# A change to a kernel

A Trainium2 kernel in Tile for eight cores. Each change is traced through the code before it is run; then its result is given, and at the end why.

## The inputs

From the reference program:

~~~python
kernel_name = 'mk_audio_tower_d1_tok_audfeat768_r4_4eade9'
~~~

The reference program's inputs, by name, type and shape, before any split over the cores:

~~~text
x: bfloat16 [128, 125, 192]
L0_tok_gamma: bfloat16 [192]
L0_tok_beta: bfloat16 [192]
L0_tok_w: bfloat16 [192]
L0_tok_b: bfloat16 [1]
L0_attn_w_qkv: bfloat16 [192, 2304]
L0_attn_w_out: bfloat16 [768, 192]
L0_attn_b_out: bfloat16 [192]
L0_ffn_shared_gate: bfloat16 [192, 384]
L0_ffn_shared_up: bfloat16 [192, 384]
L0_ffn_shared_down: bfloat16 [384, 192]
L0_ffn_routed_gate: bfloat16 [3, 192, 384]
L0_ffn_routed_up: bfloat16 [3, 192, 384]
L0_ffn_routed_down: bfloat16 [3, 384, 192]
L0_ffn_router_w: bfloat16 [192, 3]
L0_ffn_routing_bias: bfloat16 [3]
~~~

## The kernel

This version passes the check below. Parts that the changes do not touch are left out, as marked.

~~~python
import numpy as np
import ml_dtypes
from contextlib import ExitStack
import concourse.bass as bass
import concourse.tile as tile
from concourse import mybir
BF = mybir.dt.bfloat16
F32 = mybir.dt.float32
I32 = mybir.dt.int32
ACT = mybir.ActivationFunctionType
ALU = mybir.AluOpType
AX = mybir.AxisListType
ET = mybir.EngineType
NB, NT, KP, D = 16, 125, 87, 192
H, DH, E, I = 12, 64, 3, 384
HP = H // 2
INNER = H * DH
BS = [4, 4, 4, 4]
NG = len(BS)
OB = [sum(BS[:g]) for g in range(NG)]
MB = max(BS)
PM = 116
PL, PR = 2 * KP, 145
PAIR = (2, 3)
def gt(g):
    return BS[g] * KP
def nch(g):
    return -(-gt(g) // PM)
def cn(g):
    return -(-gt(g) // nch(g))
def c0(g, c):
    return min(c * cn(g), gt(g) - cn(g))
EPS = 1e-5
BIG = 1e26
TAB = "exp_and_others"
TAB1 = "silu_and_others"
TAB0 = "natural_log_exp_and_others"
def input_shard_spec():
    return {"x": (("core_a", "core_b", "hbm"), None, None)}
def kernel(tc, ins, outs):
# ... lines 41 to 49 left out
    with ExitStack() as es:
        cp = es.enter_context(tc.sbuf_pool(name="const", bufs=1))
        wk = es.enter_context(tc.sbuf_pool(name="work", bufs=2))
        pp = es.enter_context(tc.psum_pool(name="ps", bufs=8))
        es.enter_context(tc.manual_schedule(engines={ET.PE, ET.Activation, ET.DVE, ET.Pool}))
        TT = nc.vector.tensor_tensor
        STT = nc.vector.scalar_tensor_tensor
        TS = nc.vector.tensor_scalar
        MM = nc.tensor.matmul
        def ps(dtype=F32):
            return pp.tile([128, 512 if dtype == F32 else 1024], dtype, name="bank", tag="bank")
        dma = nc.sync.dma_start
        cb = cp.tile([128, 128 + KP], BF, name="cb")
        tri = cp.tile([128, NT], F32, name="tri")
        x_sb = cp.tile([128, NB, D], BF, name="x_sb")
        gb = cp.tile([128, 2, D], BF, name="gb")
        xv = x[:, :, :].rearrange("b n d -> n b d")
        def load_x(g):
            dma(out=x_sb[:NT, OB[g]:OB[g] + BS[g], :], in_=xv[:, OB[g]:OB[g] + BS[g], :])
        for b0, b1 in ((0, 1), (1, 2), (2, BS[0])):
            dma(out=x_sb[:NT, b0:b1, :], in_=xv[:, b0:b1, :])
        dma(out=gb[:, 0, :], in_=ins["L0_tok_gamma"][:].partition_broadcast(128))
        dma(out=gb[:, 1, :], in_=ins["L0_tok_w"][:].partition_broadcast(128))
        dma(out=cb[:, :], in_=cb_d[:, :])
        dma(out=tri[:, :], in_=tri_d[:, :])
        load_x(1)
        wqkv = cp.tile([128, 2, 3 * INNER], BF, name="wqkv")
        dma(out=wqkv[:, 0, :], in_=ins["L0_attn_w_qkv"][0:128, :])
        dma(out=wqkv[64:128, 1, :], in_=ins["L0_attn_w_qkv"][128:192, :])
        load_x(2)
        load_x(3)
        ident = cb[:, 0:128]
        iota = cb[:, 128:128 + KP]
        idf = cp.tile([128, 128], F32, name="idf")
        dma(out=x_sb[NT:NT + 1, :, :], in_=ins["L0_attn_b_out"][:].partition_broadcast(NB).unsqueeze(0))
        wo = cp.tile([128, HP, D], BF, name="wo")
        dma(out=wo[:, :, :], in_=ins["L0_attn_w_out"][:, :].rearrange("(a p) d -> p a d", p=128))
        rw = cp.tile([128, 3, E], BF, name="rw")
        rwd = ins["L0_ffn_router_w"]
        dma(out=rw[:, 0, :], in_=rwd[0:128, :])
        dma(out=rw[0:64, 1, :], in_=rwd[128:192, :])
        dma(out=rw[64:128, 1, :], in_=rwd[0:64, :])
        dma(out=rw[:, 2, :], in_=rwd[64:192, :])
        rb = cp.tile([128, E], BF, name="rb")
        dma(out=rb[:, :], in_=ins["L0_ffn_routing_bias"][:].partition_broadcast(128))
        wgu = cp.tile([128, 2, 2, 4, I], BF, name="wgu")
        for j, nm in enumerate(("gate", "up")):
            s = ins["L0_ffn_shared_" + nm]
            r = ins["L0_ffn_routed_" + nm]
            dma(out=wgu[:, 0, j, 0, :], in_=s[0:128, :])
            dma(out=wgu[0:64, 1, j, 0, :], in_=s[128:192, :])
            dma(out=wgu[:, 0, j, 1:4, :], in_=r[:, 0:128, :].rearrange("e k i -> k e i"))
            dma(out=wgu[0:64, 1, j, 1:4, :], in_=r[:, 128:192, :].rearrange("e k i -> k e i"))
        wd = cp.tile([128, 4, 3, D], BF, name="wd")
        dma(out=wd[:, 0, :, :], in_=ins["L0_ffn_shared_down"][:, :].rearrange("(a p) d -> p a d", p=128))
        dma(out=wd[:, 1:4, :, :].rearrange("p e a d -> p (e a) d"),
            in_=ins["L0_ffn_routed_down"][:, :, :].rearrange("e (a p) d -> p (e a) d", p=128))
        ones = cp.tile([128, 1], BF, name="ones")
        P = cp.tile([128, NB, PL + KP + PR], BF, name="P")
        V1 = [cp.tile([128, MB, H, DH + 1], BF, name=f"V{i}") for i in range(2)]
        zz = cp.tile([128, NB, H], F32, name="zz")
        am = cp.tile([128, 4], F32, name="am")
        fl = cp.tile([128, 1], F32, name="fl")
        epst = cp.tile([128, 1], F32, name="epst")
        nc.gpsimd.memset(epst[:, :], EPS)
        mhalf = cp.tile([128, MB], F32, name="mhalf")
        einv = cp.tile([128, nch(NG - 1) * E], F32, name="einv")
        nmr = cp.tile([128, NB], F32, name="nmr")
        nc.gpsimd.memset(mhalf[:, :], -0.5)
        nc.gpsimd.memset(P[96:128, 0:BS[0], PL:PL + KP], 1.0)
        nc.vector.memset(wqkv[0:64, 1, :], 0.0)
        nc.vector.memset(V1[0][:, :, :, DH:], 1.0)
        warm = cp.tile([128, 512], BF, name="warm")
        nc.vector.memset(warm[:, :], 0.0)
        nc.gpsimd.memset(P[96:128, OB[1]:OB[2], PL:PL + KP], 1.0)
        nc.gpsimd.memset(V1[1][:, :, :, DH:], 1.0)
        nc.gpsimd.memset(ones[:, :], 1.0)
        nc.gpsimd.memset(fl[:, :], 0.0)
        nc.gpsimd.memset(P[:, 0:OB[1], PL + KP:], 0.0)
        nc.gpsimd.memset(P[96:128, OB[2]:, PL:PL + KP], 1.0)
        nc.gpsimd.tensor_copy(out=idf[:, :], in_=ident)
        def fills():
            nc.gpsimd.memset(einv[:, :], float(np.exp(-1.0)))
            nc.gpsimd.memset(P[:, :, 0:PL], 0.0)
            nc.gpsimd.memset(P[:, OB[1]:, PL + KP:], 0.0)
            nc.gpsimd.memset(wgu[64:128, 1, :, :, :].bitcast(F32), 0.0)
        nc.scalar.preload_act_table_set(TAB0)
        gw = cp.tile([128, D], F32, name="gw")
        junk = cp.tile([128, 2, D], F32, name="junk")
        gsum = cp.tile([128, 1], F32, name="gsum")
        xn = cp.tile([128, NB, D], BF, name="xn")
        rank = cp.tile([128, NB], F32, name="rank")
        sc = cp.tile([128, NB], F32, name="sc")
        rstd = cp.tile([128, NB], F32, name="rstd")
        mv = cp.tile([128, NB, 2], F32, name="mv")
        G = [dict() for _ in range(NG)]
        MC = max(nch(g) for g in range(NG))
        def rsqrt(o, var, tmp):
            nc.gpsimd.tensor_scalar(out=tmp, in0=var, scalar1=EPS, scalar2=None, op0=ALU.add)
            nc.gpsimd.tensor_tensor(out=o, in0=tmp, in1=mhalf[:o.shape[0], 0:o.shape[1]], op=ALU.pow)
        ticks = [0]
        due = {}
        def defer(d, f):
            due.setdefault(ticks[0] + d, []).append(f)
        def run(fs):
            for f in fs:
                ticks[0] += 1
                for q in due.pop(ticks[0], []):
                    q()
                f()
        def chain(fs, first=1, per=1):
            for i, f in enumerate(fs):
                defer(first + i // per, f)
        def flush():
            while due:
                ticks[0] += 1
                for q in due.pop(ticks[0], []):
                    q()
        def sel_a(g, per=1):
# ... lines 169 to 172 left out
            dot = wk.tile([128, MB], F32, name="dot")
            st = wk.tile([128, MB, 6], F32, name="st")
            t = wk.tile([128, 5, MB], F32, name="tsm")
            ib = wk.tile([128, MB], I32, name="ib")
            mean, var = mv[:n, gs, 0], mv[:n, gs, 1]
            y, y2, a, u, v = (t[:n, i, 0:nb] for i in range(5))
            def bn(i):
                nc.vector.bn_stats(out=st[:n, i, :], in_=x_sb[:n, bs[i], :])
            def ag(i):
                nc.vector.bn_aggr(out=mv[:n, bs[i], :], in_=st[:n, i, :])
            def dt(i):
                STT(out=junk[:n, i % 2], in0=x_sb[:n, bs[i], :], scalar=-1.0, in1=gw[:n], op0=ALU.mult, op1=ALU.mult,
                    accum_out=dot[:n, i:i + 1])
            def acts():
                nc.scalar.activation(out=v, in_=var, func=ACT.Ln, bias=epst[:n, 0:1])
                nc.scalar.activation(out=y, in_=v, func=ACT.Exp, scale=-0.5)
            def sq():
                TT(out=y2, in0=y, in1=y, op=ALU.mult)
            def vy():
                STT(out=a, in0=var, scalar=EPS, in1=y2, op0=ALU.add, op1=ALU.mult)
            def wf():
                TS(out=a, in0=a, scalar1=-0.5, scalar2=1.5, op0=ALU.mult, op1=ALU.add)
            def yw():
                TT(out=y, in0=y, in1=a, op=ALU.mult)
            def shift():
                TS(out=ib[:n, 0:nb], in0=v.bitcast(I32), scalar1=1, scalar2=None, op0=ALU.arith_shift_right)
            def magic():
                TS(out=y.bitcast(I32), in0=ib[:n, 0:nb], scalar1=-1, scalar2=0x5f375a86, op0=ALU.mult, op1=ALU.add)
            def ve():
                TS(out=v, in0=var, scalar1=EPS, scalar2=None, op0=ALU.add)
            def cen():
                STT(out=u, in0=mean, scalar=gsum[:n, 0:1], in1=dot[:n, 0:nb], op0=ALU.mult, op1=ALU.add)
            def rs():
                TT(out=rstd[:n, gs], in0=y, in1=a, op=ALU.mult)
            def nm():
                STT(out=nmr[:n, gs], in0=mean, scalar=-1.0, in1=rstd[:n, gs], op0=ALU.mult, op1=ALU.mult)
            def sc1():
                TT(out=sc[:n, gs], in0=u, in1=rstd[:n, gs], op=ALU.mult)
            def norm():
                for b in bs:
                    if g == 0:
                        nc.scalar.activation(out=xn[:n, b, :], in_=x_sb[:n, b, :], func=ACT.Identity,
                                             scale=rstd[:n, b:b + 1], bias=nmr[:n, b:b + 1])
                    else:
                        nc.gpsimd.tensor_scalar(out=xn[:n, b, :], in0=x_sb[:n, b, :], scalar1=rstd[:n, b:b + 1],
                                                scalar2=nmr[:n, b:b + 1], op0=ALU.mult, op1=ALU.add)
            def weights():
                STT(out=gw[:], in0=gb[:, 0, :], scalar=-1.0, in1=gb[:, 1, :], op0=ALU.mult, op1=ALU.mult, accum_out=gsum[:])
            def both(*f):
                return lambda: [q() for q in f]
            B = lambda i: (lambda: bn(i))
            A = lambda i: (lambda: ag(i))
            T = lambda i: (lambda: dt(i))
# ... lines 226 to 238 left out
        def sel_b(g):
            bs = range(OB[g], OB[g] + BS[g])
            n = NT
            if g == 0:
                sr = [ps() for _ in bs]
                row = lambda i: sr[i][:n, 0:n]
            else:
                sr = [ps() for _ in range(-(-BS[g] // 4))]
                row = lambda i: sr[i // 4][:n, (i % 4) * n:(i % 4 + 1) * n]
            for i, b in enumerate(bs):
                nc.tensor.transpose(row(i), in_=sc[:n, b:b + 1].to_broadcast([n, n]), identity=idf[:n, :n])
            jk = wk.tile([128, 2, NT], BF, name="jk")
            def rk(b, i):
                STT(out=jk[:n, i % 2], in0=row(i), scalar=sc[:n, b:b + 1], in1=tri[:n],
                    op0=ALU.subtract, op1=ALU.is_gt, accum_out=rank[:n, b:b + 1])
            def oh(b):
                TS(out=P[:n, b, PL:PL + KP], in0=iota[:n], scalar1=rank[:n, b:b + 1], scalar2=None, op0=ALU.is_equal)
            for i, b in enumerate(bs):
                rk(b, i)
                if i > 0:
                    oh(b - 1)
            oh(bs[-1])
        def sel_c(g):
            n = NT
            T = gt(g)
            G[g]["xnT"] = xnT = wk.tile([128, 2, MB * KP], BF, name="xnT")
            for k in range(2):
                gx = ps()
                for i in range(BS[g]):
                    b = OB[g] + i
                    MM(gx[:, i * KP:(i + 1) * KP], lhsT=xn[:n, b, k * 64:k * 64 + 128], rhs=P[:n, b, PL:PL + KP],
                       start=True, stop=True)
                if k == 0 or g > 0:
                    nc.scalar.copy(out=xnT[:, k, 0:T], in_=gx[:, 0:T])
                else:
                    nc.vector.tensor_copy(out=xnT[:, k, 0:T], in_=gx[:, 0:T])
        def alloc_qkv(g):
            G[g]["qT"] = wk.tile([128, HP, MB * KP], BF, name="qT")
            G[g]["kT"] = wk.tile([128, HP, MB * KP], BF, name="kT")
            G[g]["oT"] = wk.tile([128, HP, MB * KP], BF, name="oT", bufs=3)
        def qk_unit(g, p):
            xnT = G[g]["xnT"]
            T = gt(g)
            for j in range(2):
                t = ps()
                e0 = j * INNER + p * 128
                for k in range(2):
                    MM(t[:, 0:T], lhsT=wqkv[:, k, e0:e0 + 128], rhs=xnT[:, k, 0:T], start=(k == 0), stop=(k == 1))
                if j == 0:
                    nc.scalar.copy(out=G[g]["qT"][:, p, 0:T], in_=t[:, 0:T])
                else:
                    (nc.scalar.copy if p % 2 else nc.vector.tensor_copy)(out=G[g]["kT"][:, p, 0:T], in_=t[:, 0:T])
        def v_unit(g, b):
            xnT = G[g]["xnT"]
            bs = slice(b * KP, (b + 1) * KP)
            for j in range(2):
                t = ps()
                e0 = 2 * INNER + j * 384
                for k in range(2):
                    MM(t[:KP, 0:384], lhsT=xnT[:, k, bs], rhs=wqkv[:, k, e0:e0 + 384], start=(k == 0), stop=(k == 1))
                nc.scalar.copy(out=V1[g % 2][:KP, b, j * 6:(j + 1) * 6, 0:DH],
                               in_=t[:KP, 0:384].rearrange("p (h d) -> p h d", h=6))
        def qkv_units(g):
            alloc_qkv(g)
            return [lambda p=p: qk_unit(g, p) for p in range(HP)] + [lambda b=b: v_unit(g, b) for b in range(BS[g])]
        def at_r(g, u, mx=False):
            qT, kT = G[g]["qT"], G[g]["kT"]
            b, hf = divmod(u, 2)
            bs = slice(b * KP, (b + 1) * KP)
            w = 3 * KP
            def scores(T, a, bb, start):
                for j in range(3):
                    for par in range(2):
                        r = slice(par * 64, par * 64 + 64)
                        MM(T[par][:KP, j * KP:(j + 1) * KP], lhsT=a[r, hf * 3 + j, bs], rhs=bb[r, hf * 3 + j, bs],
                           start=start, stop=True, skip_group_check=not start)
            if mx:
                S = [ps(), ps()]
                scores(S, qT, kT, True)
                nm = wk.tile([128, 2, 3], BF, name="nm", bufs=1)
                for par in range(2):
                    nc.vector.tensor_reduce(out=nm[:KP, par], in_=S[par][:KP, 0:w].rearrange("p (j m) -> p j m", j=3),
                                            axis=AX.X, op=ALU.max, negate=True)
            T = [ps(), ps()]
            if mx:
                for par in range(2):
                    for j in range(3):
                        MM(T[par][:KP, j * KP:(j + 1) * KP], lhsT=nm[:KP, par, j:j + 1].to_broadcast([KP, KP]),
                           rhs=ident[:KP, :KP], start=(j == 0), stop=False, skip_group_check=True)
            scores(T, kT, qT, not mx)
            at = wk.tile([128, 2, w], BF, name="at", bufs=4)
            for par in range(2):
                nc.scalar.activation(out=at[:KP, par, :], in_=T[par][:KP, 0:w], func=ACT.Exp, scale=DH ** -0.5)
            G[g]["at", u] = at
        def at_c(g, u):
            at = G[g]["at", u]
            b, hf = divmod(u, 2)
            O = ps()
            for j in range(3):
                for par in range(2):
                    i = 2 * j + par
                    MM(O[:KP, i * (DH + 1):(i + 1) * (DH + 1)], lhsT=at[:KP, par, j * KP:(j + 1) * KP],
                       rhs=V1[g % 2][:KP, b, hf * 6 + i, :], start=True, stop=True)
            if hf == 0:
                G[g]["o", b] = wk.tile([128, H, DH], BF, name="o", bufs=3)
            Ov = O[:KP, 0:6 * (DH + 1)].rearrange("p (h d) -> p h d", h=6)
            hs = slice(hf * 6, hf * 6 + 6)
            z = zz[:KP, OB[g] + b, hs]
            nc.vector.reciprocal(out=z, in_=Ov[:, :, DH])
            ob = G[g]["o", b]
            defer(1, lambda: TT(out=ob[:KP, hs, :], in0=Ov[:, :, 0:DH], in1=z.unsqueeze(2).to_broadcast([KP, 6, DH]), op=ALU.mult))
        def at_x(g, b):
            o = G[g]["o", b]
            tp = ps(BF)
            for p in range(HP):
                nc.tensor.transpose(tp[:, p * 88:p * 88 + KP], in_=o[:KP, 2 * p:2 * p + 2, :].rearrange("p h d -> p (h d)"),
                                    identity=ident[:KP, :KP])
            nc.scalar.copy(out=G[g]["oT"][:, :, b * KP:(b + 1) * KP], in_=tp[:, 0:HP * 88].rearrange("p (a n) -> p a n", a=HP)[:, :, 0:KP])
        def alloc_ffn(g):
            G[g]["h"] = wk.tile([128, MC, D], F32, name="h", bufs=3)
            G[g]["hn"] = wk.tile([128, MC, 2 * D], BF, name="hn")
            G[g]["hnT"] = wk.tile([128, 3, MB * KP], BF, name="hnT")
            G[g]["lp"] = None
        def wout(g, c):
            n = cn(g)
            hp = ps()
            hs = hp[:n, 0:D]
            if g in PAIR and c < 2:
                bl = list(range((2 * n - 1) // KP + 1))
                pl = lambda b: P[:NT + 1, OB[g] + b, PL - b * KP + c:PL - b * KP + c + 2 * (n - 1) + 1:2]
                ol = lambda p: G[g]["oT"][:, p, c:c + 2 * (n - 1) + 1:2]
            else:
                t0 = c0(g, c)
                bl = list(range(t0 // KP, (t0 + n - 1) // KP + 1))
                pl = lambda b: P[:NT + 1, OB[g] + b, PL + t0 - b * KP:PL + t0 - b * KP + n]
                ol = lambda p: G[g]["oT"][:, p, t0:t0 + n]
            for i, b in enumerate(bl):
                MM(hs, lhsT=pl(b), rhs=x_sb[:NT + 1, OB[g] + b, :], start=(i == 0), stop=False)
            for p in range(HP):
                MM(hs, lhsT=ol(p), rhs=wo[:, p, :], start=False, stop=(p == HP - 1))
            st = wk.tile([128, 6], F32, name="st2")
            nc.vector.bn_stats(out=st[:n, :], in_=hs)
            nc.scalar.copy(out=G[g]["h"][:n, c, :], in_=hs)
            m2 = wk.tile([128, 4], F32, name="m2", bufs=4)
            def stat():
                nc.vector.bn_aggr(out=m2[:n, 0:2], in_=st[:n, :])
                rsqrt(m2[:n, 2:3], m2[:n, 1:2], m2[:n, 3:4])
                if g == NG - 1:
                    nc.gpsimd.tensor_scalar(out=m2[:n, 3:4], in0=m2[:n, 0:1], scalar1=m2[:n, 2:3], scalar2=-1.0,
                                            op0=ALU.mult, op1=ALU.mult)
            G[g]["m2", c] = m2
            if g == NG - 1:
                stat()
                chain([lambda: None, lambda: None, lambda: ln_a(g, c), lambda: ln_b(g, c)])
            else:
                chain([stat, lambda: None, lambda: None, lambda: ln_a(g, c), lambda: ln_b(g, c)])
        def ln_a(g, c):
            n = cn(g)
            h, m2 = G[g]["h"], G[g]["m2", c]
            hf = wk.tile([128, D], F32, name="hf", bufs=3)
            outs2 = [hf[:n, :], G[g]["hn"][:n, c, 0:D]]
            if g == NG - 1:
                nc.scalar.activation(out=outs2.pop(0), in_=h[:n, c, :], func=ACT.Identity, scale=m2[:n, 2:3], bias=m2[:n, 3:4])
            for o in outs2:
                TS(out=o, in0=h[:n, c, :], scalar1=m2[:n, 0:1], scalar2=m2[:n, 2:3], op0=ALU.subtract, op1=ALU.mult)
            G[g]["hf", c] = hf
        def ln_b(g, c):
            n = cn(g)
            hn, hf = G[g]["hn"], G[g]["hf", c]
            (nc.vector if g == NG - 1 else nc.gpsimd).tensor_tensor(out=hn[:n, c, D:], in0=hf[:n], in1=hn[:n, c, 0:D], op=ALU.subtract)
        def tr(g, c):
            n = cn(g)
            hn, hnT = G[g]["hn"], G[g]["hnT"]
            tp = ps(BF)
            for k in range(3):
                nc.tensor.transpose(tp[:, k * PM:k * PM + n], in_=hn[:n, c, k * 128:(k + 1) * 128], identity=ident[:n, :n])
            nc.scalar.copy(out=hnT[:, :, c0(g, c):c0(g, c) + n], in_=tp[:, 0:3 * PM].rearrange("p (k n) -> p k n", k=3)[:, :, 0:n])
        def router(g):
            n = cn(g)
            NCH = nch(g)
            hnT = G[g]["hnT"]
            lp = ps()
            for c in range(NCH):
                for k in range(3):
                    MM(lp[:n, c * E:(c + 1) * E], lhsT=hnT[:, k, c0(g, c):c0(g, c) + n], rhs=rw[:, k, :],
                       start=(k == 0), stop=(k == 2))
            r = wk.tile([128, 4, MC, E], F32, name="r")[:, :, 0:NCH, :]
            m = wk.tile([128, 2, MC, 1], F32, name="m")[:, :, 0:NCH, :]
            TT(out=r[:n, 0], in0=lp[:n, 0:NCH * E].rearrange("p (c e) -> p c e", c=NCH),
               in1=rb[:n].unsqueeze(1).to_broadcast([n, NCH, E]), op=ALU.add)
            if g == NG - 1:
                nc.gpsimd.tensor_tensor(out=r[:n, 1], in0=einv[:n].rearrange("p (c e) -> p c e", c=NCH), in1=r[:n, 0], op=ALU.pow)
            else:
                nc.scalar.activation(out=r[:n, 1], in_=r[:n, 0], func=ACT.Exp, scale=-1.0)
            G[g]["cw"] = cw = wk.tile([128, MC, E], F32, name="cw")[:, 0:NCH, :]
            kp = r[:n, 2]
            chain([
                lambda: TS(out=r[:n, 1], in0=r[:n, 1], scalar1=1.0, scalar2=None, op0=ALU.add),
                lambda: nc.vector.reciprocal(out=r[:n, 0], in_=r[:n, 1]),
                lambda: nc.vector.tensor_reduce(out=m[:n, 0], in_=r[:n, 0], axis=AX.X, op=ALU.min),
                lambda: TT(out=r[:n, 1], in0=r[:n, 0], in1=m[:n, 0].to_broadcast([n, NCH, E]), op=ALU.not_equal),
                lambda: TT(out=m[:n, 1], in0=r[:n, 1, :, 1:2], in1=r[:n, 1, :, 2:3], op=ALU.mult),
                lambda: (TS(out=kp[:, :, 0:1], in0=m[:n, 1], scalar1=-1.0, scalar2=1.0, op0=ALU.mult, op1=ALU.add),
                         STT(out=kp[:, :, 1:2], in0=m[:n, 1], scalar=1.0, in1=r[:n, 1, :, 2:3], op0=ALU.add, op1=ALU.subtract),
                         nc.vector.tensor_copy(out=kp[:, :, 2:3], in_=r[:n, 1, :, 2:3])),
                lambda: TT(out=r[:n, 1], in0=kp, in1=r[:n, 0], op=ALU.mult),
                lambda: nc.vector.tensor_reduce(out=m[:n, 0], in_=r[:n, 1], axis=AX.X, op=ALU.add),
                lambda: nc.vector.reciprocal(out=m[:n, 1], in_=m[:n, 0]),
                lambda: TS(out=r[:n, 3], in0=r[:n, 1], scalar1=(1.0 if g == NG - 1 else 0.5), scalar2=None, op0=ALU.mult),
                lambda: TT(out=cw[:n], in0=r[:n, 3], in1=m[:n, 1].to_broadcast([n, NCH, E]), op=ALU.mult)], first=3 if g == NG - 1 else 1, per=3 if g == NG - 1 else 1)
        def gu_units(g):
            G[g]["hT"] = hT = wk.tile([128, 4, 3, MB * KP], BF, name="hT")
            T = gt(g)
            hnT = G[g]["hnT"]
            def unit(e, it):
                q = []
                for j in range(2):
                    q.append(ps())
                    for k in range(2):
                        MM(q[j][:, 0:T], lhsT=wgu[:, k, j, e, it * 128:(it + 1) * 128], rhs=hnT[:, k, 0:T],
                           start=(k == 0), stop=(k == 1))
                th = wk.tile([128, 4 * PM], F32, name="th", bufs=3)
                sg = wk.tile([128, 4 * PM], BF, name="sg", bufs=3)
                nc.scalar.activation(out=th[:, 0:T], in_=q[0][:, 0:T], func=ACT.Tanh, scale=0.5)
                if g == NG - 1:
                    pool = 2 if it == 0 and e < 3 else 1
                else:
                    pool = (0, 2, 1)[it] if e == 3 else (0, 2, 2)[it]
                if g == NG - 2 and 3 * e + it >= 7:
                    pool = min(pool, 1)
                if pool:
                    us = wk.tile([128, 4 * PM], BF, name="us", bufs=3)
                    nc.scalar.copy(out=us[:, 0:T], in_=q[1][:, 0:T])
                def fin():
                    if pool == 2:
                        nc.gpsimd.tensor_tensor(out=hT[:, e, it, 0:T], in0=us[:, 0:T], in1=sg[:, 0:T], op=ALU.mult)
                    elif pool:
                        TT(out=hT[:, e, it, 0:T], in0=us[:, 0:T], in1=sg[:, 0:T], op=ALU.mult)
                    else:
                        TT(out=hT[:, e, it, 0:T], in0=q[1][:, 0:T], in1=sg[:, 0:T], op=ALU.mult)
                defer(1, lambda: STT(out=sg[:, 0:T], in0=th[:, 0:T], scalar=1.0, in1=q[0][:, 0:T], op0=ALU.add, op1=ALU.mult))
                defer(2, fin)
            return [lambda e=e, it=it: unit(e, it) for e in range(4) for it in range(3)]
        def dn_units(g):
            hT, h, cw = G[g]["hT"], G[g]["h"], G[g]["cw"]
            n = cn(g)
            if g in PAIR:
                ys = cm[0].ys[g]
                yo = lambda c: ys[c // 2][:n, c % 2 * D:c % 2 * D + D]
            else:
                y = wk.tile([128, MC, D + 2], BF, name="y")
                yo = lambda c: y[:n, c, 0:D]
            def unit(c):
                dn = [ps(), ps()]
                for e in range(4):
                    for it in range(3):
                        MM(dn[e // 2][:n, (e % 2) * D:(e % 2 + 1) * D], lhsT=hT[:, e, it, c0(g, c):c0(g, c) + n],
                           rhs=wd[:, e, it, :], start=(it == 0), stop=(it == 2))
                a = wk.tile([128, D], F32, name="a", bufs=4)
                def acc(e):
                    STT(out=(yo(c) if e == 3 else a[:n]), in0=dn[e // 2][:n, (e % 2) * D:(e % 2 + 1) * D],
                        scalar=(cw[:n, c, e - 1:e] if e else 0.5), in1=(a[:n] if e else h[:n, c, :]),
                        op0=ALU.mult, op1=ALU.add)
                acc(0)
                for e in range(1, 4):
                    defer(e, lambda e=e: acc(e))
            us = [lambda c=c: unit(c) for c in range(nch(g))]
            return us if g in PAIR else us + [lambda: defer(4, lambda: send(g, y))]
        ov = out[:, :, :].rearrange("b k d -> (b k) d").rearrange("(r t) d -> t r d", r=8)
        def store(g, c, ev):
            s = c * cn(g) - c0(g, c)
            t0 = OB[g] * KP + c0(g, c)
            dma(out=ov[t0 + s:t0 + cn(g)], in_=ev[s:cn(g), :, 0:D])
        def send(g, y):
            ev = [wk.tile([128, 8, D + 2], BF, name=f"ev{c}", bufs=1) for c in range(nch(g))]
# ... lines 514 to 521 left out
            def rest():
                cc.wait_inc(recv, inc, acquire=[e[:cn(g), :, 0:D] for e in ev])
                es2.close()
                for c in range(nch(g)):
                    store(g, c, ev[c])
            defer(8, rest)
        class Comm:
            def __init__(self, gs):
                self.gs = gs
                self.ys = {g: [wk.tile([128, 2 * D + 2], BF, name="yp0"), wk.tile([128, D], BF, name="yp1")] for g in gs}
                self.ev = {g: [wk.tile([128, 8, 2 * D + 2], BF, name="evp0"), wk.tile([64, 8, 2 * D], BF, name="evp1")] for g in gs}
                self.n = cn(gs[0])
                self.stack = ExitStack()
                self.inc = {}
            def part(self, g, i):
                n = self.n
                return self.ev[g][0][:n, :, 0:self.width(g)] if i == 0 else self.ev[g][1][:n // 2]
            def width(self, g):
                return 2 * D + 2 * (g == NG - 1)
            def enter(self):
                self.cc = self.stack.enter_context(tc.collective(
                    replica_groups=[list(range(8))], shared_outs=[self.part(g, i) for g in self.gs for i in range(2)],
                    sems=2 * len(self.gs)))
            def sem(self, g, i):
                return self.cc.sems[2 * self.gs.index(g) + i]
            def send(self, g, i):
                n = self.n
                y, ev = self.ys[g][i], self.ev[g][i]
                if i == 0:
                    ops = [(self.part(g, 0), y[:n, 0:self.width(g)])]
                else:
                    ops = [(ev[:n // 2, :, c * D:(c + 1) * D], y[c:n:2, :]) for c in range(2)]
                self.inc[g, i] = sum(self.cc.remote_dma_broadcast_einops(o, a, remote_sem=self.sem(g, i), repeat="R p f -> S p R f")
                                     for o, a in ops)
            def recv(self, g, i):
                n = self.n
                self.cc.wait_inc(self.sem(g, i), self.inc[g, i], acquire=[self.part(g, i)])
                if (g, i) == (self.gs[-1], 1):
                    self.stack.close()
                t0 = OB[g] * KP + 2 * n * i
                w = 2 * n if i == 0 else n
                o = out[:, :, :].rearrange("b k d -> (b k) d").rearrange("(r t) d -> r t d", r=8)
                dma(out=o[:, t0:t0 + w, :].rearrange("r (p c) d -> p r (c d)", c=2),
                    in_=self.ev[g][0][:n, :, 0:2 * D] if i == 0 else self.ev[g][1][:n // 2])
            def steps(self, g):
                return [lambda: self.send(g, 0), lambda: self.send(g, 1), lambda: self.recv(g, 0), lambda: self.recv(g, 1)]
        cm = [None]
        def finish(g):
            h, hnT = G[g]["h"], G[g]["hnT"]
            n = cn(g)
            W = [2 * n, n]
            hf = wk.tile([128, 4, 3, MB * KP], BF, name="hT")[:, :, :, :].rearrange("p e i t -> p (e i t)")
            hx = [hf[:, 0:24 * n].rearrange("p (f t) -> p f t", f=12), hf[:, 24 * n:36 * n].rearrange("p (f t) -> p f t", f=12)]
            ys = cm[0].ys[g]
            a = [wk.tile([128, D], F32, name=f"al{c}", bufs=1) for c in range(3)]
            op = {}
            def glu(i, f0, nf, copy):
# ... lines 579 to 587 left out
                sg = wk.tile([128, 4 * PM], BF, name="sg", bufs=3)[:, 0:w]
                nc.scalar.activation(out=sg, in_=q[0][:, 0:w], func=ACT.Silu)
                if copy:
                    us = wk.tile([128, 4 * PM], BF, name="us", bufs=3)[:, 0:w]
# ... lines 592 to 596 left out
            def down(e, c, its=(0, 1, 2), pool=False):
# ... lines 598 to 606 left out
                if pool:
                    t = wk.tile([128, D], F32, name="td", bufs=4)
                    nc.scalar.activation(out=t[:n], in_=dn[:n, 0:D], func=ACT.Copy, scale=w)
                    defer(1, lambda: nc.gpsimd.tensor_tensor(out=o, in0=t[:n], in1=r, op=ALU.add))
                else:
                    STT(out=o, in0=dn[:n, 0:D], scalar=w, in1=r, op0=ALU.mult, op1=ALU.add)
            def flag():
                zf = zz[:KP].rearrange("p b h -> p (b h)")
                nc.vector.tensor_reduce(out=am[:KP, 0:1], in_=zf, axis=AX.X, op=ALU.max)
                nc.vector.tensor_reduce(out=am[:KP, 1:2], in_=zf, axis=AX.X, op=ALU.min)
                chain([lambda: (TS(out=am[:KP, 2:3], in0=am[:KP, 0:1], scalar1=BIG, scalar2=None, op0=ALU.is_lt),
                                TS(out=am[:KP, 3:4], in0=am[:KP, 1:2], scalar1=1.0 / BIG, scalar2=None, op0=ALU.is_gt)),
                       lambda: TT(out=am[:KP, 2:3], in0=am[:KP, 2:3], in1=am[:KP, 3:4], op=ALU.mult),
                       lambda: TS(out=fl[:KP], in0=am[:KP, 2:3], scalar1=-1.0, scalar2=1.0, op0=ALU.mult, op1=ALU.add),
                       lambda: nc.vector.tensor_copy(out=ys[0][:PM, 2 * D:], in_=fl[:PM].to_broadcast([PM, 2]))])
            A = [lambda f=f: glu(0, 2 * f, 2, f != 5) for f in range(6)]
            B = [lambda e=e: glu(1, 3 * e, 3, e < 2) for e in range(4)]
            dA = [[lambda e=e, c=c: down(e, c, pool=e == 0) for c in range(2)] for e in range(4)]
            dB = [lambda e=e: down(e, 2, pool=False) for e in range(3)]
            dB += [lambda: down(3, 2, (0, 1)), lambda: down(3, 2, (2,))]
            return A, B, dA, dB, flag
        def att(g, mx=False):
            nu = 2 * BS[g]
            def step(u):
                if u % 2 == 1 and u >= 3:
                    at_x(g, u // 2 - 1)
                if u == 6 and g not in PAIR:
                    wout(g, 0)
                at_c(g, u)
                if u + 2 < nu:
                    at_r(g, u + 2, mx)
            return [lambda u=u: step(u) for u in range(nu)]
        def post(g):
            ws = [lambda c=c: wout(g, c) for c in range(nch(g))]
            return ws[:g in PAIR] + [lambda: at_x(g, BS[g] - 1)] + ws[1:] + [lambda c=c: tr(g, c) for c in range(nch(g))] + [lambda: router(g)]
        def merge(a, b, ins=(), at=()):
            na, nb = len(a), len(b)
            r = []
            i = k = 0
            for j in range(nb + 1):
                while k < len(ins) and at[k] <= j:
                    r.append(ins[k])
                    k += 1
                while i < na and (2 * i + 1) * nb <= 2 * j * na:
                    r.append(a[i])
                    i += 1
                if j < nb:
                    r.append(b[j])
            return r + a[i:] + list(ins[k:])
        wp = ps()
        for _ in range(12):
            MM(wp[:, :], lhsT=warm[:, 0:128], rhs=warm[:, :], start=True, stop=True)
        sel_a(0)
        sel_b(0)
        sel_c(0)
        q0 = qkv_units(0)
        run([lambda: sel_a(1, 2)] + q0[:7] + [lambda: None, lambda: sel_b(1)] + q0[7:] + [lambda: sel_c(1), fills])
        nop = lambda: None
        run([lambda: at_r(0, 0), lambda: at_r(0, 1)])
        gu = dn = []
        L = [[], [1, 2, 4, 5, 7, 9, 11], [1, 2, 4, 5, 7, 9, 11], [0, 1, 1, 2, 3, 4, 5, 7]]
        for g in range(NG):
            alloc_ffn(g)
            pre = [lambda: sel_a(g + 2, 2 if g == 0 else 1)] if g + 2 < NG else []
            sel = [lambda: sel_b(g + 2), lambda: sel_c(g + 2)] if g + 2 < NG else []
            qk = qkv_units(g + 1) if g + 1 < NG else []
            if g + 1 == NG - 1:
                vs = qk[7:]
                qk = qk[:7]
            elif g == NG - 1:
                qk = vs
            gu = gu_units(g - 1) if g > 0 else []
            late = []
            if g == NG - 1:
                gu, late = gu[:7], gu[7:]
            if g == 0:
                Q = qk[:8] + sel[:1] + qk[8:] + [nop] + sel[1:]
            else:
                Q = dn[:1] + qk[:1] + dn[1:2] + qk[1:2] + dn[2:] + qk[2:] + gu[:6] + sel[:1] + gu[6:10] + sel[1:] + gu[10:]
            nxt = [lambda: at_r(g + 1, 0), lambda: at_r(g + 1, 1)] if g + 1 < NG else []
            run(pre + merge(att(g), Q, post(g - 1) if g > 0 else (), L[g]) + nxt)
            dn = dn_units(g - 1) if 0 < g < NG - 1 else []
        gl = NG - 1
        R = lambda: router(gl)
        W = [lambda c=c: wout(gl, c) for c in range(3)]
        Tr = [lambda c=c: tr(gl, c) for c in range(3)]
        nc.scalar.preload_act_table_set(TAB1)
        cm[0] = cc = Comm((gl - 1, gl))
        A, B, dA, dB, flag = finish(gl)
        run(late[:1] + [lambda: at_x(gl, BS[gl] - 1)] + W[:2] + late[1:3] + [cc.enter] + Tr[:1] + late[3:4] + Tr[1:2] + W[2:] + late[4:])
        dl = dn_units(gl - 1)
        s2, s3 = cc.steps(gl - 1), cc.steps(gl)
        run(A[:2] + dl[:1] + A[2:3] + Tr[2:] + dl[1:2] + [R] + dl[2:] + A[3:4] + dA[0] + A[4:5] + s2[:1] + A[5:6] + s2[1:2] + [flag] + dA[1]
            + B[:1] + dA[2] + s2[2:] + B[1:2] + dA[3] + s3[:1] + B[2:3] + dB[:1] + B[3:] + dB[1:] + s3[1:3])
        flush()
        bp = ps()
        n = cn(gl)
        MM(bp[:1, 0:8], lhsT=ones[:n, 0:1], rhs=cc.ev[gl][0][:n, :, 2 * D], start=True, stop=True)
        bad = cp.tile([1, 1], mybir.dt.int32, name="bad")
        nbf = cp.tile([1, 1], F32, name="nbf")
        nc.vector.tensor_reduce(out=nbf[:], in_=bp[:1, 0:8], axis=AX.X, op=ALU.add)
        nc.vector.tensor_copy(out=bad[:], in_=nbf[:])
        nbad = nc.values_load(bad[:1, :1], min_val=0, max_val=8 * 128)
        s3[3]()
        def fb_att(g):
            alloc_ffn(g)
            return [lambda: at_r(g, 0, True), lambda: at_r(g, 1, True)] + att(g, True) + [nop, nop] + sum([[f, nop, nop] for f in post(g)], [nop] * 6)
        with tc.If(nbad > 0):
            for g in range(NG):
# ... lines 716 to 734 left out
~~~

## The check

Each version is built for the chip and then run in the instruction-level simulator with its race detector on. The run must end, and the outputs must be finite and agree with the reference within bounds. A version can fail by a data race, a semaphore race, a deadlock, NaN or inf, wrong values, a read of memory that it has not written, or a refusal by the build. The simulator fills memory that was never written with NaN and refuses most reads of bytes that still belong to an earlier tile. Tile gives a tile its slot at its first write; tiles of one tag take their slots in the order in which the code first writes them, while other ready work may be reordered; a deadlock over slots is found when the kernel is built.

## Change 1, to the kernel above

~~~diff
--- before.py
+++ after.py
@@ -74,8 +74,14 @@
         dma(out=tri[:, :], in_=tri_d[:, :])
         load_x(1)
         wqkv = cp.tile([128, 2, 3 * INNER], BF, name="wqkv")
-        dma(out=wqkv[:, 0, :], in_=ins["L0_attn_w_qkv"][0:128, :])
-        dma(out=wqkv[64:128, 1, :], in_=ins["L0_attn_w_qkv"][128:192, :])
+        wq = ins["L0_attn_w_qkv"]
+        CB = slice(INNER, 2 * INNER + INNER // 2)
+        CA = (slice(0, INNER), slice(2 * INNER + INNER // 2, 3 * INNER))
+        dma(out=wqkv[0:64, 0, :], in_=wq[0:64, :])
+        dma(out=wqkv[64:128, 1, :], in_=wq[128:192, :])
+        dma(out=wqkv[64:128, 0, CA[0]], in_=wq[64:128, CA[0]])
+        dma(out=wqkv[0:64, 1, CB], in_=wq[64:128, CB])
+        dma(out=wqkv[64:128, 0, CA[1]], in_=wq[64:128, CA[1]])
         load_x(2)
         load_x(3)
         ident = cb[:, 0:128]
@@ -84,22 +90,21 @@
         dma(out=x_sb[NT:NT + 1, :, :], in_=ins["L0_attn_b_out"][:].partition_broadcast(NB).unsqueeze(0))
         wo = cp.tile([128, HP, D], BF, name="wo")
         dma(out=wo[:, :, :], in_=ins["L0_attn_w_out"][:, :].rearrange("(a p) d -> p a d", p=128))
-        rw = cp.tile([128, 3, E], BF, name="rw")
+        rw = cp.tile([128, 2, E], BF, name="rw")
         rwd = ins["L0_ffn_router_w"]
+        nc.gpsimd.memset(rw[0:64, 1, :], 0.0)
         dma(out=rw[:, 0, :], in_=rwd[0:128, :])
-        dma(out=rw[0:64, 1, :], in_=rwd[128:192, :])
-        dma(out=rw[64:128, 1, :], in_=rwd[0:64, :])
-        dma(out=rw[:, 2, :], in_=rwd[64:192, :])
+        dma(out=rw[64:128, 1, :], in_=rwd[128:192, :])
         rb = cp.tile([128, E], BF, name="rb")
         dma(out=rb[:, :], in_=ins["L0_ffn_routing_bias"][:].partition_broadcast(128))
         wgu = cp.tile([128, 2, 2, 4, I], BF, name="wgu")
         for j, nm in enumerate(("gate", "up")):
-            s = ins["L0_ffn_shared_" + nm]
+            w1 = ins["L0_ffn_shared_" + nm]
             r = ins["L0_ffn_routed_" + nm]
-            dma(out=wgu[:, 0, j, 0, :], in_=s[0:128, :])
-            dma(out=wgu[0:64, 1, j, 0, :], in_=s[128:192, :])
-            dma(out=wgu[:, 0, j, 1:4, :], in_=r[:, 0:128, :].rearrange("e k i -> k e i"))
-            dma(out=wgu[0:64, 1, j, 1:4, :], in_=r[:, 128:192, :].rearrange("e k i -> k e i"))
+            for k, rows, d0 in (((0, slice(0, 128), 0), (1, slice(64, 128), 128)), ((0, slice(0, 64), 0), (1, slice(0, 128), 64)))[j]:
+                d1 = d0 + rows.stop - rows.start
+                dma(out=wgu[rows, k, j, 0, :], in_=w1[d0:d1, :])
+                dma(out=wgu[rows, k, j, 1:4, :], in_=r[:, d0:d1, :].rearrange("e k i -> k e i"))
         wd = cp.tile([128, 4, 3, D], BF, name="wd")
         dma(out=wd[:, 0, :, :], in_=ins["L0_ffn_shared_down"][:, :].rearrange("(a p) d -> p a d", p=128))
         dma(out=wd[:, 1:4, :, :].rearrange("p e a d -> p (e a) d"),
@@ -117,7 +122,9 @@
         nmr = cp.tile([128, NB], F32, name="nmr")
         nc.gpsimd.memset(mhalf[:, :], -0.5)
         nc.gpsimd.memset(P[96:128, 0:BS[0], PL:PL + KP], 1.0)
-        nc.vector.memset(wqkv[0:64, 1, :], 0.0)
+        nc.vector.memset(wqkv[0:64, 1, CA[0]], 0.0)
+        nc.vector.memset(wqkv[64:128, 0, CB], 0.0)
+        nc.vector.memset(wqkv[0:64, 1, CA[1]], 0.0)
         nc.vector.memset(V1[0][:, :, :, DH:], 1.0)
         warm = cp.tile([128, 512], BF, name="warm")
         nc.vector.memset(warm[:, :], 0.0)
@@ -132,7 +139,8 @@
             nc.gpsimd.memset(einv[:, :], float(np.exp(-1.0)))
             nc.gpsimd.memset(P[:, :, 0:PL], 0.0)
             nc.gpsimd.memset(P[:, OB[1]:, PL + KP:], 0.0)
-            nc.gpsimd.memset(wgu[64:128, 1, :, :, :].bitcast(F32), 0.0)
+            nc.gpsimd.memset(wgu[0:64, 1, 0, :, :].bitcast(F32), 0.0)
+            nc.gpsimd.memset(wgu[64:128, 0, 1, :, :].bitcast(F32), 0.0)
         nc.scalar.preload_act_table_set(TAB0)
         gw = cp.tile([128, D], F32, name="gw")
         junk = cp.tile([128, 2, D], F32, name="junk")
@@ -276,31 +284,64 @@
             G[g]["qT"] = wk.tile([128, HP, MB * KP], BF, name="qT")
             G[g]["kT"] = wk.tile([128, HP, MB * KP], BF, name="kT")
             G[g]["oT"] = wk.tile([128, HP, MB * KP], BF, name="oT", bufs=3)
+        class Unit:
+            def __init__(self, lhsT, rhs, view, post):
+                self.lhsT, self.rhs, self.view, self.post = lhsT, rhs, view, post
+            def mm(self, j, k, rows, start):
+                MM(self.view(self.q[j]), lhsT=self.lhsT(j, k, rows), rhs=self.rhs(j, k, rows), start=start, stop=not start,
+                   skip_group_check=True)
+            def full(self):
+                self.q = [ps(), ps()]
+                for j in range(2):
+                    self.mm(j, j, slice(0, 128), True)
+            def half(self):
+                for j in (1, 0):
+                    self.mm(j, 1 - j, slice(64 - 64 * j, 128 - 64 * j), False)
+            def __call__(self):
+                self.q = [ps(), ps()]
+                for j in range(2):
+                    self.mm(j, j, slice(0, 128), True)
+                    self.mm(j, 1 - j, slice(0, 128), False)
+                self.post(self.q)
+        class Step:
+            def __init__(self, pre, r):
+                self.pre, self.r = pre, r
+            def __call__(self):
+                for f in (self.pre, self.r):
+                    if f:
+                        f()
+        def fuse(items, back=3):
+            o = []
+            for f in items:
+                if isinstance(f, Step) and f.r:
+                    j = next((i for i in range(max(0, len(o) - back), len(o)) if isinstance(o[i], Unit)), None)
+                    if j is not None:
+                        u = o.pop(j)
+                        if f.pre:
+                            o.append(f.pre)
+                        o.append(lambda u=u, f=f: (u.full(), u.half(), u.post(u.q), f.r()))
+                        continue
+                o.append(f)
+            return o
         def qk_unit(g, p):
-            xnT = G[g]["xnT"]
             T = gt(g)
-            for j in range(2):
-                t = ps()
-                e0 = j * INNER + p * 128
-                for k in range(2):
-                    MM(t[:, 0:T], lhsT=wqkv[:, k, e0:e0 + 128], rhs=xnT[:, k, 0:T], start=(k == 0), stop=(k == 1))
-                if j == 0:
-                    nc.scalar.copy(out=G[g]["qT"][:, p, 0:T], in_=t[:, 0:T])
-                else:
-                    (nc.scalar.copy if p % 2 else nc.vector.tensor_copy)(out=G[g]["kT"][:, p, 0:T], in_=t[:, 0:T])
+            def post(q):
+                nc.scalar.copy(out=G[g]["qT"][:, p, 0:T], in_=q[0][:, 0:T])
+                (nc.scalar.copy if p % 2 else nc.vector.tensor_copy)(out=G[g]["kT"][:, p, 0:T], in_=q[1][:, 0:T])
+            return Unit(lambda j, k, r: wqkv[r, k, j * INNER + p * 128:j * INNER + p * 128 + 128],
+                        lambda j, k, r: G[g]["xnT"][r, k, 0:T], lambda t: t[:, 0:T], post)
         def v_unit(g, b):
-            xnT = G[g]["xnT"]
             bs = slice(b * KP, (b + 1) * KP)
-            for j in range(2):
-                t = ps()
-                e0 = 2 * INNER + j * 384
-                for k in range(2):
-                    MM(t[:KP, 0:384], lhsT=xnT[:, k, bs], rhs=wqkv[:, k, e0:e0 + 384], start=(k == 0), stop=(k == 1))
-                nc.scalar.copy(out=V1[g % 2][:KP, b, j * 6:(j + 1) * 6, 0:DH],
-                               in_=t[:KP, 0:384].rearrange("p (h d) -> p h d", h=6))
+            e0 = lambda j: 2 * INNER + (1 - j) * 384
+            def post(q):
+                for j in range(2):
+                    nc.scalar.copy(out=V1[g % 2][:KP, b, (1 - j) * 6:(2 - j) * 6, 0:DH],
+                                   in_=q[j][:KP, 0:384].rearrange("p (h d) -> p h d", h=6))
+            return Unit(lambda j, k, r: G[g]["xnT"][r, k, bs], lambda j, k, r: wqkv[r, k, e0(j):e0(j) + 384],
+                        lambda t: t[:KP, 0:384], post)
         def qkv_units(g):
             alloc_qkv(g)
-            return [lambda p=p: qk_unit(g, p) for p in range(HP)] + [lambda b=b: v_unit(g, b) for b in range(BS[g])]
+            return [qk_unit(g, p) for p in range(HP)] + [v_unit(g, b) for b in range(BS[g])]
         def at_r(g, u, mx=False):
             qT, kT = G[g]["qT"], G[g]["kT"]
             b, hf = divmod(u, 2)
@@ -357,7 +398,7 @@
         def alloc_ffn(g):
             G[g]["h"] = wk.tile([128, MC, D], F32, name="h", bufs=3)
             G[g]["hn"] = wk.tile([128, MC, 2 * D], BF, name="hn")
-            G[g]["hnT"] = wk.tile([128, 3, MB * KP], BF, name="hnT")
+            G[g]["hnT"] = wk.tile([128, 4, MB * KP], BF, name="hnT")
             G[g]["lp"] = None
         def wout(g, c):
             n = cn(g)
@@ -410,18 +451,18 @@
             n = cn(g)
             hn, hnT = G[g]["hn"], G[g]["hnT"]
             tp = ps(BF)
-            for k in range(3):
-                nc.tensor.transpose(tp[:, k * PM:k * PM + n], in_=hn[:n, c, k * 128:(k + 1) * 128], identity=ident[:n, :n])
-            nc.scalar.copy(out=hnT[:, :, c0(g, c):c0(g, c) + n], in_=tp[:, 0:3 * PM].rearrange("p (k n) -> p k n", k=3)[:, :, 0:n])
+            for k, d in enumerate((0, 64, D, D + 64)):
+                nc.tensor.transpose(tp[:, k * PM:k * PM + n], in_=hn[:n, c, d:d + 128], identity=ident[:n, :n])
+            nc.scalar.copy(out=hnT[:, :, c0(g, c):c0(g, c) + n], in_=tp[:, 0:4 * PM].rearrange("p (k n) -> p k n", k=4)[:, :, 0:n])
         def router(g):
             n = cn(g)
             NCH = nch(g)
             hnT = G[g]["hnT"]
             lp = ps()
             for c in range(NCH):
-                for k in range(3):
-                    MM(lp[:n, c * E:(c + 1) * E], lhsT=hnT[:, k, c0(g, c):c0(g, c) + n], rhs=rw[:, k, :],
-                       start=(k == 0), stop=(k == 2))
+                for k in range(4):
+                    MM(lp[:n, c * E:(c + 1) * E], lhsT=hnT[:, k, c0(g, c):c0(g, c) + n], rhs=rw[:, k % 2, :],
+                       start=(k == 0), stop=(k == 3))
             r = wk.tile([128, 4, MC, E], F32, name="r")[:, :, 0:NCH, :]
             m = wk.tile([128, 2, MC, 1], F32, name="m")[:, :, 0:NCH, :]
             TT(out=r[:n, 0], in0=lp[:n, 0:NCH * E].rearrange("p (c e) -> p c e", c=NCH),
@@ -450,13 +491,7 @@
             G[g]["hT"] = hT = wk.tile([128, 4, 3, MB * KP], BF, name="hT")
             T = gt(g)
             hnT = G[g]["hnT"]
-            def unit(e, it):
-                q = []
-                for j in range(2):
-                    q.append(ps())
-                    for k in range(2):
-                        MM(q[j][:, 0:T], lhsT=wgu[:, k, j, e, it * 128:(it + 1) * 128], rhs=hnT[:, k, 0:T],
-                           start=(k == 0), stop=(k == 1))
+            def post(q, e, it):
                 th = wk.tile([128, 4 * PM], F32, name="th", bufs=3)
                 sg = wk.tile([128, 4 * PM], BF, name="sg", bufs=3)
                 nc.scalar.activation(out=th[:, 0:T], in_=q[0][:, 0:T], func=ACT.Tanh, scale=0.5)
@@ -478,7 +513,8 @@
                         TT(out=hT[:, e, it, 0:T], in0=q[1][:, 0:T], in1=sg[:, 0:T], op=ALU.mult)
                 defer(1, lambda: STT(out=sg[:, 0:T], in0=th[:, 0:T], scalar=1.0, in1=q[0][:, 0:T], op0=ALU.add, op1=ALU.mult))
                 defer(2, fin)
-            return [lambda e=e, it=it: unit(e, it) for e in range(4) for it in range(3)]
+            return [Unit(lambda j, k, r, e=e, it=it: wgu[r, k, j, e, it * 128:(it + 1) * 128], lambda j, k, r: hnT[r, k, 0:T],
+                         lambda t: t[:, 0:T], lambda q, e=e, it=it: post(q, e, it)) for e in range(4) for it in range(3)]
         def dn_units(g):
             hT, h, cw = G[g]["hT"], G[g]["h"], G[g]["cw"]
             n = cn(g)
@@ -627,15 +663,13 @@
             return A, B, dA, dB, flag
         def att(g, mx=False):
             nu = 2 * BS[g]
-            def step(u):
+            def pre(u):
                 if u % 2 == 1 and u >= 3:
                     at_x(g, u // 2 - 1)
                 if u == 6 and g not in PAIR:
                     wout(g, 0)
                 at_c(g, u)
-                if u + 2 < nu:
-                    at_r(g, u + 2, mx)
-            return [lambda u=u: step(u) for u in range(nu)]
+            return [Step(lambda u=u: pre(u), (lambda u=u: at_r(g, u + 2, mx)) if u + 2 < nu else None) for u in range(nu)]
         def post(g):
             ws = [lambda c=c: wout(g, c) for c in range(nch(g))]
             return ws[:g in PAIR] + [lambda: at_x(g, BS[g] - 1)] + ws[1:] + [lambda c=c: tr(g, c) for c in range(nch(g))] + [lambda: router(g)]
@@ -667,7 +701,7 @@
         L = [[], [1, 2, 4, 5, 7, 9, 11], [1, 2, 4, 5, 7, 9, 11], [0, 1, 1, 2, 3, 4, 5, 7]]
         for g in range(NG):
             alloc_ffn(g)
-            pre = [lambda: sel_a(g + 2, 2 if g == 0 else 1)] if g + 2 < NG else []
+            pre = [lambda: sel_a(g + 2, 2 if g == 0 else 1)] if g + 2 < NG else [nop]
             sel = [lambda: sel_b(g + 2), lambda: sel_c(g + 2)] if g + 2 < NG else []
             qk = qkv_units(g + 1) if g + 1 < NG else []
             if g + 1 == NG - 1:
@@ -683,8 +717,8 @@
                 Q = qk[:8] + sel[:1] + qk[8:] + [nop] + sel[1:]
             else:
                 Q = dn[:1] + qk[:1] + dn[1:2] + qk[1:2] + dn[2:] + qk[2:] + gu[:6] + sel[:1] + gu[6:10] + sel[1:] + gu[10:]
-            nxt = [lambda: at_r(g + 1, 0), lambda: at_r(g + 1, 1)] if g + 1 < NG else []
-            run(pre + merge(att(g), Q, post(g - 1) if g > 0 else (), L[g]) + nxt)
+            nxt = [Step(None, lambda: at_r(g + 1, 0)), Step(None, lambda: at_r(g + 1, 1))] if g + 1 < NG else []
+            run(pre + fuse(merge(att(g), Q, post(g - 1) if g > 0 else (), L[g]) + nxt))
             dn = dn_units(g - 1) if 0 < g < NG - 1 else []
         gl = NG - 1
         R = lambda: router(gl)
~~~

### Trace

**1. Hunks in order.**
- wqkv loads: five pieces; CB = 768:1920, CA = 0:768 and 1920:2304.
- rw shrinks to two k planes, with a Pool memset of `rw[0:64, 1, :]`.
- wgu: gate and up get different row layouts.
- Vector memsets of wqkv and the Pool memsets of wgu in `fills` follow.
- `Unit`, `Step` and `fuse` are new. qk, v and gu become Units of two banks; `half` uses 64-row operands.
- hnT gets 4 planes; tr makes four transposes; router runs four k with `rw[:, k % 2, :]`.
- att returns Steps, nxt holds Steps, an absent pre becomes `[nop]`, and the run list passes through `fuse`.

**2. Is every byte of wqkv written, once?** Plane 0 rows 0:64 and plane 1 rows 64:128 come whole by DMA. Plane 0 rows 64:128: CA[0] and CA[1] by DMA, CB by memset. Plane 1 rows 0:64: CB by DMA, CA[0] and CA[1] by memset. 768 + 1152 + 384 = 2304, so the columns are covered with no overlap.

**3. Does each sum count dims 0:192 once?** sel_c uses `xn[:n, b, k * 64:k * 64 + 128]`, so xnT plane 0 is dims 0:128 and plane 1 is 64:192.
- q (j=0, CA): full on plane 0 gives 0:128; half takes plane 1, rows `64 - 64*0` = 64:128, dims 128:192.
- k (j=1, CB): full on plane 1 gives 64:192; half takes plane 0, rows 0:64.
- v: j=0 has e0 = 1920, in CA[1], stored to heads 6:12. j=1 has e0 = 1536, in CB, stored to heads 0:6, by `(1 - j) * 6:(2 - j) * 6`.

In `__call__` the second matmul covers all 128 rows, and its duplicate dims meet zero weights. Both paths agree.

**4. wgu, hnT, rw.** Gate: plane 0 has dims 0:128, plane 1 rows 64:128 has 128:192, and `wgu[0:64, 1, 0]` is zeroed. Up: plane 0 rows 0:64 has 0:64, plane 1 has 64:192, and `wgu[64:128, 0, 1]` is zeroed. tr starts at 0, 64, 192 and 256, the last ending at 384 = 2D. hnT planes 0 and 1 thus match xnT's layout. The four transposes use 4*116 = 464 of 1024 bf16 columns, with unit step and even counts (cn = 116).

In the router, rw plane 1 is zero on rows 0:64 and dims 128:192 above, so each of the high and residual parts sums 192 dims once. `glu` has its matmuls left out; the printed weights and planes give a right sum for two full-row matmuls, and nothing more can be said of it.

**5. PSUM flags.** full starts both banks with `start=True`, half adds with `start=False`. Per the Trainium skill's PSUM page, first_mm clears the bank's bits and the later matmul adds where set. The half writes the same view as the full, so every bit it meets is set. The banks q[0] and q[1] are separate tiles.

**6. Do two row tiles write one bank together?** The two halves are rows 0:64 into q[1] and rows 64:128 into q[0]: different banks. The following scores use rows 0:64 into T[0] and 64:128 into T[1], again their own tiles. What remains is the 128-row full into a bank, then a 64-row half into the same bank. The skill reports the collision for different row tiles of one tiling mode; here the first uses every row, including the second's, so these are not two disjoint tiles of one mode. The skill does not say more about a change of tile size, so a small risk stays.

**7. Can fuse put a consumer ahead of its Unit?** `f.pre` is appended before the fused Unit, so a v_unit might land after the at_c that needs it. The tight case is g = 3, where V blocks 1 to 3 are made in the same run. Q has 4 + 3 + 7 = 14 items, and the a's enter at j = 1, 3, 5, 7, 8, 10, 12, 14. The list is w0, d0, at_x, w1, a0, v1, w2, d1, tr0, a1, v2, tr1, d2, tr2, a2, send, v3, router, a3, g0, a4, …
- a1 looks at w2, d1, tr0: v1 stays where it is.
- a2 looks at tr1, d2, tr2: v2 stays, and serves a4.
- a3 looks at send, v3, router: v3 moves after a3's pre, which is at_c(3, 3) on block 1. Block 3 is first read at u = 6.

No reader is passed.

**8. The other runs.** In g = 0, 1 and 2 the moved Units belong to group g+1 or, as gu, to g-1. at_r(g+1, 0) sits in nxt, at the end, and a fused Unit posts before `f.r()`. In g = 2, a0 takes q0, a2 takes q2, a3 takes q5; at the tail gu10 and gu11 fuse with nxt. In g = 0 nxt finds nop, sel_c, a7, so nothing fuses.

**9. Deferred work, counted in ticks.** Unit plus Step becomes pre plus fused, two ticks either way; only a nxt fusion loses one. After g = 1 the tail is a7, F(gu10), F(gu11) at t. gu11's `fin` is due at t+2; the next run has nop at t+1 and d0 at t+2, and `run` executes due items before `f()`. So hT is complete before dn reads it, by that added `[nop]`. ln_b is due five ticks after wout: g = 1 has w1 at 4 with tr1 at 14, w2 at 9 with tr2 at 19; g = 3 has w2 at 7 with tr2 at 14. sel_b and sel_c in g = 0 stay at ticks 15 and 21, so sel_a's chain keeps its distance.

**10. Bank slots.** A fused item opens four banks, and the next pre at most three. gu's q[1] is read at t+2, before that tick opens more. dn's second bank waits until t+3: after d1 in g = 2 come q1 (2) and w2 (1); after d2 come tr0 (1) and a1 (3). Counts stay below eight, so no cycle over slots appears.

**11. Names, operands, space.** xnT is fetched when the lambdas run, after sel_c. The local `post` and `pre` shadow only inside their functions. lhsT and rhs take the same rows, starting at 0 or 64. The Pool memsets touch SBUF only. hnT grows by 696 bytes in each of two slots; the total cannot be formed. Fallback lines are partly left out; Units and Steps are callable there.

**12. Weighing.** No fault followed. The riskiest new access is the 64-row accumulation from `half` into a bank just written by `full`; it is closed by queue order on overlapping rows and by `self.q[j]`, which gives each half its own bank. The forecast is that the version passes.

Verdict before the run: it passes the check (chance of passing: 84 in 100).

### Result

The version passed the check.

## Why change 1 passed

A near version read memory that it had not written, or went out of bounds:

~~~text
concourse.bass_interp.WorkerFailure: Worker process crashed during simulation: 1 (exit code 1), 2 (exit code 1), 3 (exit code 1), 4 (exit code 1), 5 (exit code 1), 6 (exit code 1), 7 (exit code 1), 8 (exit code 1)
Worker 1 raised RuntimeError: Attempt to read data for sbuf tensor hT_789 (id: 85) accessed memory that's uninitialized
(The other workers' errors are in this exception's `raised`, and on stderr.)
~~~

From that version to this one:

~~~diff
--- before.py
+++ after.py
@@ -315,5 +315,5 @@
             for f in items:
                 if isinstance(f, Step) and f.r:
-                    j = next((i for i in range(len(o) - 1, max(-1, len(o) - 1 - back), -1) if isinstance(o[i], Unit)), None)
+                    j = next((i for i in range(max(0, len(o) - back), len(o)) if isinstance(o[i], Unit)), None)
                     if j is not None:
                         u = o.pop(j)
@@ -702,5 +702,5 @@
         for g in range(NG):
             alloc_ffn(g)
-            pre = [lambda: sel_a(g + 2, 2 if g == 0 else 1)] if g + 2 < NG else []
+            pre = [lambda: sel_a(g + 2, 2 if g == 0 else 1)] if g + 2 < NG else [nop]
             sel = [lambda: sel_b(g + 2), lambda: sel_c(g + 2)] if g + 2 < NG else []
             qk = qkv_units(g + 1) if g + 1 < NG else []
~~~

The easiest place to break is the join between two `run` calls. In the run for g = 1, `fuse` moves the last two gate/up `Unit`s into the two `Step`s of `nxt`, so one of them takes the run's last tick, t. It is the last one, gu11, where the search takes the oldest `Unit` in reach, and gu10 in the near version, whose search takes the nearest first. Its `post` defers the `sg` product to t+1 and `fin`, the write of `hT[:, e, it, 0:T]`, to t+2. In the run for g = 2 the merged list starts with `dn[:1]`, whose matmuls read all twelve (e, it) blocks of `hT`.

With the old `else []` that item falls on t+1. The reads are then issued before the last `fin`, when one block of `hT` has never been written. The near version's message fits: `hT_789` "accessed memory that's uninitialized". It names no reader, but `dn[:1]` in g = 2 is the first reader of any `hT` in the code, and by this count it is issued too early. In g = 3, `wout(2, 0)` comes first and puts the down unit on t+2, already late enough.

`else [nop]` moves `dn[:1]` in g = 2 to t+2, and `run` calls `due.pop(ticks[0], [])` before `f()`, so `fin` comes first. The other line that differs, the search in `fuse`, changes at this join only which `Unit` is last: under either search one `fin` falls on t+2, so with `else []` the fault would stay. In the kernel before the change, the two unfused items of `nxt` took t+1 and t+2. The rule comes from the code: deferred work counts ticks, and a read must be issued after its write.

The trace in hindsight. The forecast was right, and step 9 decided it: it put `fin` at t+2 and rested `hT` on "that added `[nop]`", which the near run confirms. Step 9 also holds a false count: "g = 3 has w2 at 7 with tr2 at 14". With the `nop` as tick 1, w2 is at 8 and tr2 at 15; the gap of seven stands, so nothing follows from it. The result settles step 6's doubt about the 64-row accumulation for the simulator only; on a chip it is not run. Steps 4 and 11 touched left-out lines of `glu` and the fallback and said so. The build bears out step 10's conclusion that there is no cycle over slots; it does not check each count there.

To carry over. When a change merges list items whose side effects are deferred by ticks, recount the ticks from the last producer to its first reader across the boundary between two runs, including groups where the prefix list is empty.
